# A change to a kernel

A Trainium2 kernel in Tile. Each change is traced through the code before it is run; then its result is given, and at the end why.

## The inputs

From the reference program:

~~~python
kernel_name = 'mk_xattn_seq_d4_seqx_r4_b4bd35'
~~~

The reference program's inputs, by name, type and shape:

~~~text
x: float32 [4, 512, 512]
ctx_2048: float32 [4, 512, 512]
mask_Bx1xSxS2_ff0: float32 [4, 1, 512, 512]
mask_BxS2_ik0: int32 [4, 512]
L0_xattn_Wq: float32 [512, 512]
L0_xattn_bq: float32 [512]
L0_xattn_Wk: float32 [512, 128]
L0_xattn_bk: float32 [128]
L0_xattn_Wv: float32 [512, 128]
L0_xattn_bv: float32 [128]
L0_xattn_Wo: float32 [512, 512]
L0_xattn_bo: float32 [512]
L0_xattn_gamma: float32 [512]
L0_xattn_beta: float32 [512]
L1_xattn_ln1_w: float32 [512]
L1_xattn_ln1_b: float32 [512]
L1_xattn_ln2_w: float32 [512]
L1_xattn_ln2_b: float32 [512]
L1_xattn_maa_x: float32 [512]
L1_xattn_maa_w: float32 [512]
L1_xattn_maa_k: float32 [512]
L1_xattn_maa_v: float32 [512]
L1_xattn_maa_r: float32 [512]
L1_xattn_maa_g: float32 [512]
L1_xattn_maa_w1: float32 [512, 160]
L1_xattn_maa_w2: float32 [5, 32, 512]
L1_xattn_time_decay: float32 [512]
L1_xattn_decay_w1: float32 [512, 64]
L1_xattn_decay_w2: float32 [64, 512]
L1_xattn_faaaa: float32 [32, 16, 1]
L1_xattn_Wr: float32 [512, 512]
L1_xattn_Wk: float32 [512, 512]
L1_xattn_Wv: float32 [512, 512]
L1_xattn_Wg: float32 [512, 512]
L1_xattn_Wo: float32 [512, 512]
L1_xattn_gn_w: float32 [512]
L1_xattn_gn_b: float32 [512]
L1_xattn_fmaa_k: float32 [512]
L1_xattn_fmaa_r: float32 [512]
L1_xattn_fWk: float32 [512, 512]
L1_xattn_fWr: float32 [512, 512]
L1_xattn_fWv: float32 [512, 512]
L2_xattn_ln1_w: float32 [512]
L2_xattn_ln1_b: float32 [512]
L2_xattn_ln2_w: float32 [512]
L2_xattn_ln2_b: float32 [512]
L2_xattn_maa_x: float32 [512]
L2_xattn_maa_w1: float32 [512, 160]
L2_xattn_maa_w2: float32 [5, 32, 512]
L2_xattn_maa_stack: float32 [5, 512]
L2_xattn_time_decay: float32 [512]
L2_xattn_decay_w1: float32 [512, 64]
L2_xattn_decay_w2: float32 [64, 512]
L2_xattn_faaaa: float32 [32, 16]
L2_xattn_Wr: float32 [512, 512]
L2_xattn_Wk: float32 [512, 512]
L2_xattn_Wv: float32 [512, 512]
L2_xattn_Wg: float32 [512, 512]
L2_xattn_Wo: float32 [512, 512]
L2_xattn_gn_w: float32 [512]
L2_xattn_gn_b: float32 [512]
L2_xattn_ffn_maa_k: float32 [512]
L2_xattn_ffn_maa_r: float32 [512]
L2_xattn_ffn_Wk: float32 [512, 512]
L2_xattn_ffn_Wr: float32 [512, 512]
L2_xattn_ffn_Wv: float32 [512, 512]
L3_xattn_q_w: float32 [512, 512]
L3_xattn_q_b: float32 [512]
L3_xattn_kv_w: float32 [512, 1024]
L3_xattn_kv_b: float32 [1024]
L3_xattn_out_w: float32 [512, 512]
L3_xattn_out_b: float32 [512]
L3_xattn_postnorm_w: float32 [512]
L3_xattn_mlp_w1: float32 [512, 2048]
L3_xattn_mlp_b1: float32 [2048]
L3_xattn_mlp_w2: float32 [2048, 512]
L3_xattn_mlp_b2: float32 [512]
~~~

## The kernel

This version passes the check below. Parts that the changes do not touch are left out, as marked.

~~~python
from contextlib import ExitStack
import concourse.bass as bass
import concourse.tile as tile
from concourse import mybir
from concourse._compat import with_exitstack
from concourse.masks import make_identity
F32 = mybir.dt.float32
I32 = mybir.dt.int32
AF = mybir.ActivationFunctionType
ALU = mybir.AluOpType
AX = mybir.AxisListType
PSUM = bass.MemoryType.PSUM
P = 128
B, L, C = 4, 512, 512
KC = C // P
LT = L // P
HS = 16
TS = 256
BUFS = {"mix": 4, "cx": 3}
NW = 4
NVEC = 15
(V_MAAX, V_MAA, V_DECAY, V_LN1W, V_LN1B, V_GNW, V_GNB, V_LN2W, V_LN2B, V_FK, V_FR) = (
# ... lines 23 to 25 left out
def tile_xattn_rwkv_perceiver(ctx: ExitStack, tc: tile.TileContext, t: dict, out: bass.AP):
    nc = tc.nc
    const = ctx.enter_context(tc.tile_pool(name="const", bufs=1))
    xpool = ctx.enter_context(tc.tile_pool(name="xres", bufs=1))
    wpool = ctx.enter_context(tc.tile_pool(name="w", bufs=NW))
    ident = const.tile([P, P], F32, name="ident")
    make_identity(nc, ident)
    mhalf = const.tile([P, TS // 4], F32, name="mhalf")
    nc.gpsimd.memset(mhalf, -0.5)
    def group_mask(n, name):
        g = P // n
        m = const.tile([P, n], F32, name=name)
        nc.gpsimd.memset(m, 1.0)
        nc.gpsimd.affine_select(
            out=m, in_=m, compare_op=ALU.is_ge, fill=0.0, base=0, pattern=[[-g, n]], channel_multiplier=1
        )
        nc.gpsimd.affine_select(
            out=m, in_=m, compare_op=ALU.is_ge, fill=0.0, base=g - 1, pattern=[[g, n]], channel_multiplier=-1
        )
        return m
    mask16 = group_mask(8, "mask16")
    xn = [[xpool.tile([P, C], F32, name=f"x_{b}_{lt}") for lt in range(LT)] for b in range(B)]
    def load_w(src, name):
        w = wpool.tile([P, KC, C], F32, tag="w", name=name)
        nc.sync.dma_start(w, src.rearrange("(k p) n -> p k n", p=P))
        return w
    def row_bcast(pool, src, n, name):
        r = pool.tile([P, n], F32, name=name)
        nc.sync.dma_start(r, src[None, :].to_broadcast([P, n]))
        return r
    def mm(ps, pairs):
        for i, (lhsT, rhs) in enumerate(pairs):
            nc.tensor.matmul(ps, lhsT, rhs, start=(i == 0), stop=(i == len(pairs) - 1))
    def inv_sqrt(pool, var, n, scale, eps, tag):
        r = pool.tile([P, n], F32, tag=tag, name=tag)
        nc.vector.tensor_scalar(r, var, scale, eps, ALU.mult, ALU.add)
        nc.gpsimd.tensor_tensor(r, r, mhalf[:, :n], ALU.pow)
        return r
    def layer_norm(pool, tiles, eps, dst):
        n = len(tiles)
        mv = pool.tile([P, n, 2], F32, tag="ln_mv", name="ln_mv")
        for i, x in enumerate(tiles):
            st = pool.tile([P, 6], F32, tag="ln_st", name="ln_st", bufs=2)
            nc.vector.bn_stats(st, x)
            nc.vector.bn_aggr(mv[:, i, :], st)
        rstd = inv_sqrt(pool, mv[:, :, 1], n, 1.0, eps, "ln_rs")
        for i, x in enumerate(tiles):
            nc.vector.tensor_scalar(dst[i], x, mv[:, i, 0:1], rstd[:, i : i + 1], ALU.subtract, ALU.mult)
    def layer0():
        NG, NKV, HD = 4, 8, 16
        NR = 4
        with (
            tc.tile_pool(name="l0c", bufs=1) as cp,
            tc.tile_pool(name="l0b", bufs=2) as bp,
            tc.tile_pool(name="l0s", bufs=2) as sp,
            tc.tile_pool(name="l0ps", bufs=6, space=PSUM) as ps_s,
            tc.tile_pool(name="l0pt", bufs=1, space=PSUM) as ps_t,
            tc.tile_pool(name="l0po", bufs=1, space=PSUM) as ps_o,
        ):
            wk = cp.tile([P, KC, P], F32, name="wk")
            nc.sync.dma_start(wk, t["L0_Wk"].rearrange("(k p) n -> p k n", p=P))
            bk = cp.tile([P, 1], F32, name="bk")
            nc.sync.dma_start(bk, t["L0_bk"][:, None])
            bq = cp.tile([P, NG], F32, name="bq")
            nc.sync.dma_start(bq, t["L0_bq"])
            wq = wv = wo = bv = bo = gamma = beta = None
            par = mask16.rearrange("p (r a) -> p a r", a=2)
            pm2 = cp.tile([P, 2], F32, name="pm2")
            nc.vector.tensor_reduce(pm2, par, AX.X, ALU.add)
            bkm = cp.tile([P, 2], F32, name="bkm")
            nc.vector.tensor_scalar(bkm, pm2, bk, None, ALU.mult)
            one2 = cp.tile([P, 2], F32, name="one2")
            first = ident.rearrange("p (r a c) -> p a r c", a=2, c=HD)[:, :, :, 0]
            nc.vector.tensor_reduce(one2, first, AX.X, ALU.add)
            for a in range(2):
                nc.vector.tensor_tensor(bkm[:, a : a + 1], bkm[:, a : a + 1], one2[:, 1 - a : 2 - a], ALU.add)
            nc.vector.tensor_scalar(bq, bq, 0.25, None, ALU.mult)
            mxs = cp.tile([P, 2, LT, P], F32, name="mxs")
            nc.gpsimd.memset(mxs, 0.0)
            st = {}
            def loads(b):
                nonlocal wq, wv, bv
                d = st[b] = {"q": [None] * NG, "nm": [None] * LT, "nmT": [None] * LT, "o2": None}
                cT = d["cT"] = bp.tile([P, KC, L], F32, tag="cT", name="cT", bufs=1)
                nc.sync.dma_start(cT, t["ctxT"][:, b * L : (b + 1) * L].rearrange("(k p) n -> p k n", p=P))
                yield
                if wq is None:
                    wq = load_w(t["L0_Wq"], "l0_wq")
                xT = d["xT"] = bp.tile([P, KC, L], F32, tag="xT", name="xT", bufs=1)
                nc.sync.dma_start(xT, t["xT"][:, b * L : (b + 1) * L].rearrange("(k p) n -> p k n", p=P))
                if wv is None:
                    wv = cp.tile([P, KC, P], F32, name="wv")
                    nc.sync.dma_start(wv, t["L0_Wv"].rearrange("(k p) n -> p k n", p=P))
                    bv = row_bcast(cp, t["L0_bv"], P, "bv")
                yield
            def mask(b, lt):
                nm = st[b]["nm"][lt] = bp.tile([P, L], F32, tag="nm", name="nm", bufs=5)
                nc.sync.dma_start(nm, t["mask0"][b, 0, lt * P : (lt + 1) * P, :])
            def residual(b):
                nonlocal wo, bo, gamma, beta
                if wo is None:
                    wo = load_w(t["L0_Wo"], "l0_wo")
                    bo = row_bcast(cp, t["L0_bo"], C, "bo")
                    gamma = row_bcast(cp, t["L0_gamma"], C, "gamma")
                    beta = row_bcast(cp, t["L0_beta"], C, "beta")
                for lt in range(LT):
                    nc.sync.dma_start(xn[b][lt], t["x"][b, lt * P : (lt + 1) * P, :])
            def keys(b):
                d = st[b]
                km = d["km"] = bp.tile([P, 2, L], F32, tag="km", name="km")
                pk = ps_s.tile([P, L], F32, tag="s", name="pk")
                mm(pk, [(wk[:, k, :], d["cT"][:, k, :]) for k in range(KC)])
                for a in range(2):
                    nc.scalar.activation(
                        km[:, a, :], pk, AF.Identity, bias=bkm[:, a : a + 1], scale=pm2[:, a : a + 1]
                    )
            def vals(b):
                d = st[b]
                vp = d["vp"] = bp.tile([P, LT, NKV, 2 * HD], F32, tag="vp", name="vp")
                nc.gpsimd.memset(vp, 0.0)
                nc.gpsimd.memset(vp[:, :, :, HD : HD + 1], 1.0)
                pv = ps_s.tile([P, LT, NKV, HD], F32, tag="s", name="pv")
                for s in range(LT):
                    mm(
                        pv[:, s].rearrange("p h d -> p (h d)"),
                        [(d["cT"][:, k, s * P : (s + 1) * P], wv[:, k, :]) for k in range(KC)],
                    )
                for s in range(LT):
                    nc.vector.tensor_tensor(
                        vp[:, s, :, :HD], pv[:, s], bv.rearrange("p (h d) -> p h d", d=HD), ALU.add
                    )
            def query(b, g):
                d = st[b]
                q = d["q"][g] = bp.tile([P, L], F32, tag="q", name="q", bufs=3)
                pq = ps_s.tile([P, L], F32, tag="s", name="pq")
                mm(pq, [(wq[:, k, g * P : (g + 1) * P], d["xT"][:, k, :]) for k in range(KC)])
                nc.scalar.activation(q, pq, AF.Identity, bias=bq[:, g : g + 1], scale=0.25)
            def maskT(b, s):
                d = st[b]
                pt = ps_s.tile([P, L], F32, tag="s", name="ptm")
                for lt in range(LT):
                    nc.tensor.transpose(pt[:, lt * P : (lt + 1) * P], d["nm"][lt][:, s * P : (s + 1) * P], ident)
                nmT = d["nmT"][s] = bp.tile([P, L], F32, tag="nmT", name="nmT", bufs=5)
                nc.scalar.copy(nmT, pt)
            def scores(u):
                b, g, a, lt = u
                d = st[b]
                ps = []
                for r in range(NR):
                    rs = slice(32 * r, 32 * r + 32)
                    psc = ps_s.tile([P, L], F32, tag="s", name="psc")
                    nc.tensor.matmul(
                        psc,
                        d["q"][g][rs, lt * P : (lt + 1) * P],
                        d["km"][rs, a, :],
                        start=True,
                        stop=True,
                        tile_position=(32 * r, 0),
                    )
                    ps.append(psc)
                for r in range(NR):
                    sc = sp.tile([P, L], F32, tag="sc", name="sc", bufs=2)
                    c = 32 * r + HD * (1 - a)
                    nc.vector.tensor_tensor_reduce(
                        sc, ps[r], d["nm"][lt], 1.0, -3.0e38, ALU.add, ALU.max, mxs[:, a, lt, c : c + 1]
                    )
            def lowered(u):
                b, g, a, _ = u
                d = st[b]
                pt = ps_t.tile([P, LT, P], F32, tag="t", name="pmx")
                for lt in range(LT):
                    nc.tensor.transpose(pt[:, lt, :], mxs[:, a, lt, :], ident)
                q2 = d["q2"] = sp.tile([P, L], F32, tag="q2", name="q2")
                nc.vector.tensor_tensor(q2, d["q"][g], pt.rearrange("p l q -> p (l q)"), ALU.subtract)
            def turned(u, s, aT):
                b, g, a, _ = u
                d = st[b]
                w = sp.tile([P, NR, L], F32, tag="aT", name="aT", bufs=5)
                aT.append(w)
                nmT = d["nmT"][s]
                n = 1
                for r in range(NR):
                    rs = slice(32 * r, 32 * r + 32)
                    pst = ps_s.tile([P, L], F32, tag="s", name="pst")
                    nc.tensor.matmul(
                        pst,
                        d["km"][rs, a, s * P : (s + 1) * P],
                        d["q2"][rs, :],
                        start=True,
                        stop=True,
                        tile_position=(32 * r, 0),
                    )
                    if r < n:
                        nc.vector.tensor_tensor(w[:, r, :], pst, nmT, ALU.add)
                    else:
                        nc.scalar.copy(w[:, r, :], pst)
                nc.gpsimd.tensor_tensor(
                    w[:, n:, :], w[:, n:, :], nmT[:, None, :].to_broadcast([P, NR - n, L]), ALU.add
                )
            def weights(s, aT):
                w = aT[s].rearrange("p r l -> p (r l)")
                nc.scalar.activation(w, w, AF.Exp)
            def values(u, aT, po, ss):
                b, g, a, _ = u
                for s in ss:
                    for r in range(NR):
                        nc.tensor.matmul(
                            po[32 * r : 32 * r + 32, :],
                            st[b]["vp"][:, s, 2 * r + a, :],
                            aT[s][:, r, :],
                            start=(s == 0),
                            stop=(s == LT - 1),
                            tile_position=(0, 32 * r),
                        )
            def outputs(u, po):
                b, g, a, _ = u
                d = st[b]
                o1 = sp.tile([P, L], F32, tag="o1", name="o1")
                nc.scalar.copy(o1, po)
                yield
                if d["o2"] is None:
                    d["o2"] = [
                        sp.tile([P, NR, 2, NG, HD], F32, tag="o2", name="o2", bufs=2 * LT) for _ in range(LT)
                    ]
                pn = ps_t.tile([P, LT, NR, 2 * HD], F32, tag="t", name="pn")
                for lt in range(LT):
                    nc.tensor.transpose(
                        pn[:, lt].rearrange("p r d -> p (r d)"), o1[:, lt * P : (lt + 1) * P], ident
                    )
                rs = sp.tile([P, LT, NR], F32, tag="rs", name="rs")
                nc.vector.reciprocal(rs, pn[:, :, :, HD])
                for lt in range(LT):
                    nc.vector.tensor_tensor(
                        d["o2"][lt][:, :, a, g, :],
                        pn[:, lt, :, :HD],
                        rs[:, lt, :, None].to_broadcast([P, NR, HD]),
                        ALU.mult,
                    )
            def finish(b, lt):
                o2 = st[b]["o2"][lt].rearrange("p r a g d -> p (r a g d)")
                pt = ps_t.tile([P, KC, P], F32, tag="t", name="pt2")
                for k in range(KC):
                    nc.tensor.transpose(pt[:, k, :], o2[:, k * P : (k + 1) * P], ident)
                y = sp.tile([P, KC, P], F32, tag="o1", name="o3")
                nc.scalar.copy(y, pt)
                yield
                pp = ps_s.tile([P, C], F32, tag="s", name="pp")
                mm(pp, [(y[:, k, :], wo[:, k, :]) for k in range(KC)])
                x = xn[b][lt]
                nc.gpsimd.tensor_tensor(x, x, bo, ALU.add)
                nc.vector.tensor_tensor(x, pp, x, ALU.add)
                yield
                layer_norm(sp, [x], 1e-6, [x])
                nc.gpsimd.tensor_tensor(x, x, gamma, ALU.mult)
                nc.gpsimd.tensor_tensor(x, x, beta, ALU.add)
            units = [(b, g, a, lt) for b in range(B) for g in range(NG) for a in range(2) for lt in range(LT)]
            NU = len(units) // B
            todo = {}
            def later(i, f, *args):
                todo.setdefault(i, []).append(lambda: f(*args))
            def values_of(u, aT, ss, box):
                if ss[0] == 0:
                    box.append(ps_o.tile([P, L], F32, tag="o", name="po"))
                values(u, aT, box[0], ss)
            def spread(i, gen):
                if next(gen, NU) is None:
                    later(i + 1, spread, i + 1, gen)
            for b in range(B):
                o = b * NU
                ld = loads(b)
                if b == 0:
                    for _ in ld:
                        pass
                    for lt in range(LT):
                        mask(b, lt)
                    keys(b)
                    query(b, 0)
                    vals(b)
                    for s in range(LT):
                        maskT(b, s)
                    later(0, residual, b)
                else:
                    later(o - 29, next, ld)
                    later(o - 10, next, ld)
                    later(o - 8, keys, b)
                    later(o - 6, vals, b)
                    later(o - 3, query, b, 0)
                    for s in range(LT):
                        later(o - 3 + s, mask, b, s)
                    for s in range(LT):
                        later(o + 2 + s, maskT, b, s)
                    later(o + 2, residual, b)
                for g in range(1, NG):
                    later(o + NG * 2 * g - 4, query, b, g)
                for lt in range(LT):
                    n = o + NU + 8 + 2 * lt + lt // 2
                    later(n, lambda n=n, b=b, lt=lt: spread(n, finish(b, lt)))
            for i in range(len(units) + 21):
                if i < len(units):
                    u = units[i]
                    scores(u)
                    if u[3] == LT - 1:
                        aT, box = [], []
                        later(i + 1, lowered, u)
                        for s in range(LT):
                            later(i + 2 + s, turned, u, s, aT)
                        for s in range(LT):
                            later(i + 3 + s, weights, s, aT)
                        later(i + 6, values_of, u, aT, (0, 1), box)
                        later(i + 7, values_of, u, aT, (2, 3), box)
                        later(i + 7, lambda i=i, u=u, box=box: spread(i + 7, outputs(u, box[0])))
                for f in todo.pop(i, []):
                    f()
    def recurrent():
        E = mybir.EngineType
        with tc.manual_schedule(engines={E.PE, E.DVE, E.Activation, E.Pool}):
            recurrent_layers()
    def recurrent_layers():
        NI = 4
        NT = TS // P
        units = [(li, b, hf) for li in (1, 2) for b in range(B) for hf in range(L // TS)]
        orders = {1: "wkvrg", 2: "kwvrg"}
        G = 2 * NI
        EARLY, SOON, MID, LATE = range(4)
        with (
            tc.tile_pool(name="rl", bufs=1) as lp,
            tc.tile_pool(name="rm", bufs=2) as mp,
            tc.tile_pool(name="rs", bufs=2) as sp,
            tc.tile_pool(name="rpv", bufs=1, space=PSUM) as pvr,
            tc.tile_pool(name="rpy", bufs=1, space=PSUM) as pyp,
            tc.tile_pool(name="rpp", bufs=3, space=PSUM) as pp,
        ):
            k32 = group_mask(32, "k32")
            ksel = lp.tile([P, 4, 32], F32, name="ksel")
            nc.vector.tensor_copy(ksel, k32[:, None, :].to_broadcast([P, 4, 32]))
            kself = ksel.rearrange("p a h -> p (a h)")
            g32 = lp.tile([P, 32], F32, name="g32")
            nc.vector.tensor_reduce(g32, ident.rearrange("p (a h) -> p h a", a=4), AX.X, ALU.add)
            gm32 = lp.tile([P, 32], F32, name="gm32")
            nc.vector.tensor_scalar(gm32, g32, 1.0 / HS, None, ALU.mult)
            vsel = lp.tile([P, 32, 4], F32, name="vsel")
            nc.vector.tensor_copy(vsel, g32[:, :, None].to_broadcast([P, 32, 4]))
            vself = vsel.rearrange("p h a -> p (h a)")
            gsel = lp.tile([P, 4, 32], F32, name="gsel")
            nc.vector.tensor_copy(gsel, g32[:, None, :].to_broadcast([P, 4, 32]))
            gself = gsel.rearrange("p a h -> p (a h)")
            gmean = lp.tile([P, P], F32, name="gmean")
            nc.vector.tensor_scalar(gmean, gself, 1.0 / HS, None, ALU.mult)
            W = [lp.tile([P, 8, TS + 1], F32, name=f"W{i}") for i in range(2)]
            for w_ in W:
                nc.gpsimd.memset(w_[:, :, 0:1], 0.0)
            rp = lp.tile([P, TS], F32, name="rp")
            nc.gpsimd.memset(rp, 0.0)
            stT = lp.tile([P, KC, B, 2], F32, name="stT")
            nc.sync.dma_start(stT, t["stT"].rearrange("(k p) b r -> p k b r", p=P))
            small = {}
            def load_small(li):
                n = f"L{li}_"
                d = small[li] = {}
                vec = d["vec"] = lp.tile([P, KC, NVEC], F32, tag="vec", name=n + "vec", bufs=2)
                nc.sync.dma_start(vec, t[n + "vec"].rearrange("(k p) v -> p k v", p=P))
                vk = d["vk"] = lp.tile([P, NI, NVEC], F32, tag="veck", name=n + "veck", bufs=2)
                nc.sync.dma_start(vk, t[n + "vec"].rearrange("(p i) v -> p i v", i=NI))
                u = d["u"] = lp.tile([P, NI], F32, tag="u", name=n + "u", bufs=2)
                nc.sync.dma_start(u, t[n + "u"].rearrange("h (a i) -> (h a) i", i=NI))
                vp = lp.tile([P, NI, NVEC], F32, tag="vecp", name=n + "vecp", bufs=1)
# ... lines 392 to 395 left out
                gn = d["gn"] = lp.tile([P, NI, 2], F32, tag="gnv", name=n + "gn", bufs=2)
                nc.vector.tensor_scalar(gn, vp[:, :, V_GNW : V_GNB + 1], 0.5, None, ALU.mult)
                w1 = d["w1"] = lp.tile([P, KC, 160], F32, tag="w1", name=n + "w1")
                nc.sync.dma_start(w1, t[n + "maa_w1"].rearrange("(k p) n -> p k n", p=P))
                w2 = d["w2"] = lp.tile([P, C], F32, tag="w2", name=n + "w2")
                nc.sync.dma_start(w2, t[n + "maa_w2"][0:4].rearrange("f d c -> (f d) c"))
                dw1 = d["dw1"] = lp.tile([P, KC, 64], F32, tag="dw1", name=n + "dw1")
                nc.sync.dma_start(dw1, t[n + "decay_w1"].rearrange("(k p) n -> p k n", p=P))
                dw2 = d["dw2"] = lp.tile([96, C], F32, tag="dw2", name=n + "dw2")
                nc.sync.dma_start(dw2[:64, :], t[n + "decay_w2"])
                nc.sync.dma_start(dw2[64:, :], t[n + "maa_w2"][4])
            def perm(w, i):
                return w.rearrange("p (m i) -> p i m", i=NI)[:, i]
            def flat(a):
                return a.rearrange("p a l -> p (a l)")
            def stats(tag, tiles):
                mv = sp.tile([P, NT, 2], F32, tag="mv_" + tag, name="ln_mv")
                for i, x in enumerate(tiles):
                    s6 = sp.tile([P, 6], F32, tag="ln_st", name="ln_st", bufs=4)
                    nc.vector.bn_stats(s6, x)
                    nc.vector.bn_aggr(mv[:, i, :], s6)
                nm = mv[:, :, 0]
                nc.vector.tensor_scalar(nm, nm, -1.0, None, ALU.mult)
                rstd = inv_sqrt(sp, mv[:, :, 1], NT, 1.0, 1e-5, "rs_" + tag)
                nc.gpsimd.tensor_tensor(nm, nm, rstd, ALU.mult)
                return nm, rstd
            def scaled(tag, tiles, nm, rstd):
                z = mp.tile([P, NT, C], F32, tag=tag, name="z", bufs=BUFS[tag])
                for i, x in enumerate(tiles):
                    nc.scalar.activation(
                        z[:, i], x, AF.Identity, bias=nm[:, i : i + 1], scale=rstd[:, i : i + 1]
                    )
                return z
            def turned(z, vec, xa, wi, bi):
                for k in range(0, KC, 2):
                    pt = pp.tile([P, 2, NT, P], F32, tag="p", name="ptn")
                    for a in range(2):
                        for i in range(NT):
                            nc.tensor.transpose(pt[:, a, i, :], z[:, i, (k + a) * P : (k + a + 1) * P], ident)
                    for a in range(2):
                        nc.scalar.activation(
                            xa[:, k + a, 1:],
                            pt[:, a].rearrange("p i l -> p (i l)"),
                            AF.Identity,
                            bias=vec[:, k + a, bi : bi + 1],
                            scale=vec[:, k + a, wi : wi + 1],
                        )
            st = {}
            def mixes(q):
                li, b, hf = units[q]
                n = f"L{li}_"
                if li not in small:
# ... lines 448 to 452 left out
                xa = mp.tile([P, KC, TS + 1], F32, tag="xa", name="xa", bufs=1)
                tiles = xn[b][hf * NT : (hf + 1) * NT]
                nm, rstd = stats("mix", tiles)
                yield -10, EARLY
                z = scaled("mix", tiles, nm, rstd)
                yield -9, EARLY
                turned(z, vec, xa, V_LN1W, V_LN1B)
                nc.scalar.copy(xa[:, :, 0], stT[:, :, b, 1] if hf == 0 else st[q - 1]["last"])
                last = d["last"] = sp.tile([P, KC], F32, tag="last", name="last")
# ... lines 462 to 464 left out
                sx = mp.tile([P, KC, TS], F32, tag="sx", name="sx", bufs=1)
                nc.gpsimd.tensor_tensor(sx, xa[:, :, :TS], cur, ALU.subtract)
                yield -9, LATE
                mix = mp.tile([P, KC, TS], F32, tag="mix", name="mixx", bufs=BUFS["mix"])
                for k in range(KC):
                    nc.vector.scalar_tensor_tensor(
                        mix[:, k], sx[:, k], vec[:, k, V_MAAX : V_MAAX + 1], cur[:, k], ALU.mult, ALU.add
                    )
                yield -8, EARLY
                th = sp.tile([P, 2, TS], F32, tag="th", name="th", bufs=1)
                pm = pp.tile([P, TS], F32, tag="p", name="pm")
                mm(pm, [(c["w1"][:, k, :P], mix[:, k, :]) for k in range(KC)])
                nc.scalar.activation(th[:, 0, :], pm, AF.Tanh)
                pm = pp.tile([P, TS], F32, tag="p", name="pm")
# ... lines 479 to 489 left out
                def second(pair):
                    for x in pair:
                        ms[x] = mp.tile([P, KC, TS], F32, tag="mix", name="mix_" + x, bufs=BUFS["mix"])
                    for k in range(0, KC, 2):
                        pms = {x: pp.tile([P, 2, TS], F32, tag="p", name="pmm") for x in pair}
# ... lines 495 to 512 left out
                def mixed(pair):
                    for x in pair:
                        nc.vector.tensor_tensor(ms[x], ms[x], sx, ALU.mult)
                        nc.gpsimd.tensor_tensor(ms[x], ms[x], cur, ALU.add)
                def product(x):
                    dst = d[x] = mp.tile(full, F32, tag="o_" + x, name="o_" + x)
                    wx = load_w(t[n + "W" + x], n + "w" + x)
                    for i in range(0, NI, 2):
                        pm = pp.tile([P, 2, TS], F32, tag="p", name="pm")
# ... lines 522 to 535 left out
                        if x == "g":
                            nc.scalar.activation(dst[:, i : i + 2, :], pm, AF.Tanh, scale=0.5)
                            gates.append((flat(dst[:, i : i + 2, :]), flat(pm)))
                            continue
                        nc.scalar.copy(dst[:, i : i + 2, :], pm)
# ... lines 541 to 553 left out
                pm = pp.tile([P, TS], F32, tag="p", name="pm")
                mm(pm[:64], [(c["dw1"][:, k], ms["w"][:, k, :]) for k in range(KC)])
                td = sp.tile([64, TS], F32, tag="td", name="td", bufs=1)
# ... lines 557 to 559 left out
                dst = d["w"] = mp.tile(full, F32, tag="o_w", name="o_w")
                for i in range(0, NI, 2):
                    pm = pp.tile([P, 2, TS], F32, tag="p", name="pm")
# ... lines 563 to 577 left out
                ruk = mp.tile(full, F32, tag="mix", name="ruk", bufs=BUFS["mix"])
                product("r")
                if hf == 0:
                    S = d["S"] = sp.tile([P, NI, HS], F32, tag="S", name="S")
# ... lines 582 to 588 left out
                for dst, pm in gates:
                    nc.vector.scalar_tensor_tensor(dst, dst, 1.0, pm, ALU.add, ALU.mult)
                nc.gpsimd.tensor_tensor(ruk, ruk, d["k"], ALU.mult)
                yield 0, EARLY
                pm = pp.tile([P, TS], F32, tag="p", name="al")
                mm(pm, [(kself, ruk[:, i, :]) for i in range(NI)])
                al = sp.tile([P, TS], F32, tag="al", name="al", bufs=1)
                nc.scalar.copy(al, pm)
                yield 0, LATE
                y = d["y"] = mp.tile(full, F32, tag="y", name="y")
                nc.gpsimd.tensor_tensor(y, d["v"], al[:, None, :].to_broadcast(full), ALU.mult)
            vrs = {}
            def repeated(q, e):
                vr = vrs[q, e] = pvr.tile([P, 4, 2, TS], F32, tag="vr", name="vr")
                v = st[q]["v"]
                for a in range(4):
                    rs = slice(32 * a, 32 * a + 32)
                    nc.tensor.matmul(
                        vr[:, a].rearrange("p f l -> p (f l)"),
                        vself[rs],
                        flat(v[rs, 2 * e : 2 * e + 2, :]),
                        start=True,
                        stop=True,
# ... lines 612 to 614 left out
            def begun(g):
                q, e, i = place(g)
                d = st[q]
                if units[q][2]:
                    d["S"] = st[q - 1]["S"]
                nc.scalar.activation(
                    W[g % 2][:, :, 1:], d["w"][:, i : i + 1, :].to_broadcast([P, 8, TS]), AF.Exp, scale=-1.0
                )
                kv = kvs[g] = mp.tile([P, 8, TS + 1], F32, tag="kv", name="kv")
                nc.scalar.copy(quarters(kv)[:, :, :, 0], states(q)[:, i, e])
            def place(g):
                q, j = divmod(g, G)
                return q, j // NI, j % NI
            def quarters(kv):
                return kv.rearrange("p (q f) l -> p q f l", f=2)
            def states(q):
                return st[q]["S"].rearrange("p i (q e f) -> p i e q f", e=2, f=2)
            def scan(g):
# ... lines 633 to 635 left out
                nc.vector.tensor_tensor(
                    kv[:, :, 1:],
                    vrs[q, e].rearrange("p q f l -> p (q f) l"),
                    d["k"][:, i : i + 1, :].to_broadcast(full),
                    ALU.mult,
                )
                nc.vector.tensor_tensor_scan(flat(kv), flat(W[g % 2]), flat(kv), 0.0, ALU.mult, ALU.add)
                nc.vector.tensor_tensor(
                    kv[:, :, :TS], kv[:, :, :TS], d["r"][:, i : i + 1, :].to_broadcast(full), ALU.mult
                )
            def summed(g):
                q, e, i = place(g)
                d = st[q]
                kv = kvs.pop(g)
                if units[q][2] == 0:
                    nc.scalar.copy(states(q)[:, i, e], quarters(kv)[:, :, :, TS])
                if i == 0:
                    d["py"] = pyp.tile([P, 2, TS], F32, tag="y", name="py")
# ... lines 654 to 662 left out
            def taken(g):
                q, e, i = place(g)
                ye = st[q]["y"][:, 2 * e : 2 * e + 2, :]
                nc.vector.tensor_tensor(ye, st[q]["py"], ye, ALU.add)
            def outputs(q):
                li, b, hf = units[q]
                n = f"L{li}_"
                c, d = small[li], st[q]
                y = d["y"]
                NQ = TS // 4
                full = [P, NI, TS]
                pm = pp.tile([P, TS], F32, tag="p", name="pmean")
                mm(pm, [(gmean, y[:, i, :]) for i in range(NI)])
                mean = sp.tile([P, TS], F32, tag="mean", name="mean", bufs=1)
                nc.scalar.copy(mean, pm)
                yield 9, LATE
                nc.vector.tensor_tensor(y, y, mean[:, None, :].to_broadcast(full), ALU.subtract)
                yield 10, EARLY
                sq = mp.tile(full, F32, tag="cx", name="sq", bufs=BUFS["cx"])
                nc.scalar.activation(sq, y, AF.Square)
                yield 10, SOON
                var = pp.tile([P, NQ], F32, tag="p", name="var")
# ... lines 685 to 694 left out
                yield 10, LATE
                rstd = inv_sqrt(sp, var, NQ, 1.0, 1e-5, "gn_rs")
                yield 12, LATE
                for a in range(4):
                    rs = slice(32 * a, 32 * a + 32)
                    nc.scalar.copy(rp[rs, NQ * a : NQ * a + NQ], rstd[rs])
                yield 13, EARLY
                pm = pp.tile([P, TS], F32, tag="p", name="pbc")
                mm(pm, [(gself, rp)])
                bc = sp.tile([P, TS], F32, tag="mean", name="bc", bufs=1)
                nc.scalar.copy(bc, pm)
                yield 13, LATE
                nc.vector.tensor_tensor(y, y, bc[:, None, :].to_broadcast(full), ALU.mult)
                yield 14, EARLY
                for i in range(NI):
                    nc.scalar.activation(
                        y[:, i, :], y[:, i, :], AF.Identity, bias=c["gn"][:, i, 1:2], scale=c["gn"][:, i, 0:1]
                    )
                nc.gpsimd.tensor_tensor(y, y, d["g"], ALU.mult)
                yield 15, MID
                wo = wpool.tile([P, NI, C], F32, tag="w", name=n + "wo")
# ... lines 716 to 720 left out
                for lt in range(NT):
                    pm = pp.tile([P, C], F32, tag="p", name="pm")
                    mm(pm, [(y[:, i, lt * P : (lt + 1) * P], wo[:, i, :]) for i in range(NI)])
                    pms.append(pm)
                yield 15, LATE
                for lt in range(NT):
                    x = xn[b][hf * NT + lt]
                    nc.vector.tensor_tensor(x, pms[lt], x, ALU.add)
            def channels(q):
                li, b, hf = units[q]
                n = f"L{li}_"
                vec, d = small[li]["vec"], st[q]
                xs = xn[b][hf * NT : (hf + 1) * NT]
                nm, rstd = stats("cx", xs)
                yield 21, EARLY
                z = scaled("cx", xs, nm, rstd)
                yield 22, EARLY
                xc = mp.tile([P, KC, TS + 1], F32, tag="xc", name="xc", bufs=1)
                turned(z, vec, xc, V_LN2W, V_LN2B)
                nc.scalar.copy(xc[:, :, 0], stT[:, :, b, 0] if hf == 0 else st[q - 1]["lastc"])
                last = d["lastc"] = sp.tile([P, KC], F32, tag="lastc", name="lastc")
# ... lines 742 to 744 left out
                sx = mp.tile([P, KC, TS], F32, tag="sxc", name="sxc", bufs=1)
                nc.gpsimd.tensor_tensor(sx, xc[:, :, :TS], cur, ALU.subtract)
                def shifted(name, i):
                    dst = mp.tile([P, KC, TS], F32, tag="cx", name=name, bufs=BUFS["cx"])
                    for k in range(KC):
                        nc.scalar.activation(dst[:, k], sx[:, k], AF.Copy, scale=vec[:, k, i : i + 1])
                    nc.gpsimd.tensor_tensor(dst, dst, cur, ALU.add)
                    return dst
                yield 23, EARLY
# ... lines 754 to 757 left out
                kk = mp.tile([P, KC, TS], F32, tag="cx", name="kk", bufs=BUFS["cx"])
                fk = load_w(t[n + "fWk"], n + "fk")
                for m in range(0, KC, 2):
                    pm = pp.tile([P, 2, TS], F32, tag="p", name="pm")
# ... lines 762 to 769 left out
                for lt in range(NT):
                    pr = pp.tile([P, C], F32, tag="p", name="pr")
                    mm(pr, [(xr[:, k, lt * P : (lt + 1) * P], fr[:, k, :]) for k in range(KC)])
                    prs.append(pr)
                for lt in range(NT):
                    nc.scalar.activation(rr[:, lt], prs[lt], AF.Tanh, scale=0.5)
# ... lines 776 to 778 left out
                for lt in range(NT):
                    ls = slice(lt * P, (lt + 1) * P)
                    pv = pp.tile([P, C], F32, tag="p", name="pv")
                    mm(pv, [(kk[:, k, ls], fv[:, k, :]) for k in range(KC)])
                    pvs.append(pv)
                yield 26, LATE
                for lt in range(NT):
                    nc.vector.scalar_tensor_tensor(rr[:, lt], rr[:, lt], 1.0, pvs[lt], ALU.add, ALU.mult)
                yield 27, LATE
                for lt in range(NT):
                    nc.gpsimd.tensor_tensor(xs[lt], xs[lt], rr[:, lt], ALU.add)
            steps = {}
            def follow(q, at, gen):
                g, ph = at
                steps.setdefault((G * q + g, ph), []).append((q, gen))
            for q in range(len(units)):
                follow(q, (-11, LATE), mixes(q))
                follow(q, (9, EARLY), outputs(q))
                follow(q, (19, LATE), channels(q))
            end = G * len(units)
            for g in range(-11, end + 28):
                if g == -1:
# ... lines 801 to 805 left out
                if 0 <= g < end:
                    scan(g)
                for ph in (EARLY, SOON, MID, LATE):
                    for q, gen in steps.pop((g, ph), ()):
                        at = next(gen, None)
# ... lines 811 to 816 left out
    def layer3():
        NH, HD, N = 16, 32, 2 * L
        NB = N // P
        NR = 4
        T2 = 2 * P
        with (
            tc.tile_pool(name="l3c", bufs=1) as cp,
            tc.tile_pool(name="l3b", bufs=1) as bp,
            tc.tile_pool(name="l3s", bufs=2) as sp,
            tc.tile_pool(name="l3ps", bufs=4, space=PSUM) as ps_s,
            tc.tile_pool(name="l3pt", bufs=2, space=PSUM) as ps_t,
            tc.tile_pool(name="l3po", bufs=1, space=PSUM) as ps_o,
        ):
            cols = cp.tile([P, KC, 3], F32, name="cols3")
            nc.sync.dma_start(cols, t["L3_cols"].rearrange("(k p) v -> p k v", p=P))
            nc.vector.tensor_scalar(cols[:, :, 0], cols[:, :, 0], -1.0 / HD, None, ALU.mult)
            vb = cp.tile([P, KC], F32, name="vb")
            nc.sync.dma_start(vb, t["L3_vb"].rearrange("(k p) -> p k", p=P))
            ob = row_bcast(cp, t["L3_ob"], C, "ob")
            b1 = cp.tile([P, 4 * KC], F32, name="b1")
# ... lines 837 to 839 left out
            def begin(b):
                d = st[b]
                cT = d["cT"] = bp.tile([P, KC, L], F32, tag="cT", name="cT")
                nc.sync.dma_start(cT, t["ctxT"][:, b * L : (b + 1) * L].rearrange("(k p) n -> p k n", p=P))
                mi = bp.tile([P, L], I32, tag="mi", name="mi")
                nc.sync.dma_start(mi, t["mask3"][b : b + 1, :].to_broadcast([P, L]))
                nm = d["nm"] = bp.tile([P, 2, L], F32, tag="nm", name="nm", bufs=2)
                nc.vector.tensor_scalar(nm[:, 0], mi, 0.0, 1e30, ALU.is_equal, ALU.mult)
                nc.gpsimd.memset(nm[:, 1], 0.0)
                xT = d["xT"] = bp.tile([P, KC, L], F32, tag="xT", name="xT")
                for k in range(KC):
                    pt = ps_s.tile([P, L], F32, tag="s", name="ptx")
# ... lines 852 to 856 left out
            def prep(b, m):
# ... lines 858 to 860 left out
                for x in "qkv":
                    w3[x] = bp.tile([P, KC, P], F32, tag="w3" + x, name="w3" + x, bufs=2)
                    nc.sync.dma_start(w3[x], t["L3_W" + x][:, ms].rearrange("(k p) n -> p k n", p=P))
                q = d["q", m] = bp.tile([P, L], F32, tag="q", name="q", bufs=2)
                pm = ps_s.tile([P, L], F32, tag="s", name="pq")
# ... lines 866 to 868 left out
                kT = d["k", m] = bp.tile([P, 2, L], F32, tag="kT", name="kT", bufs=2)
                v = d["v", m] = bp.tile([P, NB, P], F32, tag="v", name="v", bufs=2)
                for a, src in enumerate((d["cT"], d["xT"])):
                    pm = ps_s.tile([P, L], F32, tag="s", name="pk")
# ... lines 873 to 875 left out
                    pm = ps_s.tile([P, LT, P], F32, tag="s", name="pv")
# ... lines 877 to 880 left out
            def scores(g, a):
                b, m, lt = g
                d = st[b]
                if a == 0:
                    d["mx"] = sp.tile([P, 2, NR], F32, tag="mx", name="mx", bufs=3)
                    d["sm"] = sp.tile([P, NR], F32, tag="sm", name="sm", bufs=3)
                    d["sc"] = [sp.tile([P, 2, L], F32, tag="sc", name="sc", bufs=8) for _ in range(NR)]
                mx = d["mx"]
                ps = []
                for r in range(NR):
                    rs = slice(32 * r, 32 * r + 32)
                    psc = ps_s.tile([P, L], F32, tag="s", name="psc")
                    nc.tensor.matmul(
                        psc,
                        d["q", m][rs, lt * P : (lt + 1) * P],
                        d["k", m][rs, a, :],
                        start=True,
                        stop=True,
                        tile_position=(32 * r, 0),
                    )
                    ps.append(psc)
                for r in range(NR):
                    nc.vector.tensor_tensor_reduce(
                        d["sc"][r][:, a, :],
                        ps[r],
                        d["nm"][:, a, :],
                        1.0,
                        mx[:, 0, r : r + 1] if a else 3.0e38,
                        ALU.add,
                        ALU.min,
                        mx[:, a, r : r + 1],
                    )
            def weights(g):
                d = st[g[0]]
                mx, sm, scs = d["mx"], d["sm"], d["sc"]
                rs = sp.tile([P, NR], F32, tag="rs", name="rs", bufs=3)
                for r in range(NR):
                    sc = scs[r].rearrange("p a l -> p (a l)")
                    nc.scalar.activation(
                        sc, sc, AF.Exp, bias=mx[:, 1, r : r + 1], scale=-1.0, accum_out=sm[:, r : r + 1]
                    )
                    nc.vector.reciprocal(rs[:, r : r + 1], sm[:, r : r + 1])
                    nc.gpsimd.tensor_scalar(sc, sc, rs[:, r : r + 1], 0.0, ALU.mult, ALU.add)
                return scs
            def turned(g, scs, ss, po):
                for s in ss:
                    pt = ps_t.tile([P, NR, P], F32, tag="t", name="pt")
                    for r in range(NR):
                        nc.tensor.transpose(pt[:, r, :], scs[r][:, s // LT, s % LT * P : (s % LT + 1) * P], ident)
                    aT = sp.tile([P, NR, P], F32, tag="aT", name="aT", bufs=6)
                    if s > 4:
                        nc.vector.tensor_copy(aT, pt)
                    else:
                        nc.scalar.copy(aT, pt)
                    sums.append((g, s, aT, po))
            sums = []
            def values():
                for g, s, aT, po in sums:
                    b, m, lt = g
                    v = st[b]["v", m]
                    for r in range(NR):
                        nc.tensor.matmul(
                            po[32 * r : 32 * r + 32, :],
                            v[:, s, 32 * r : 32 * r + 32],
                            aT[:, r, :],
                            start=(s == 0),
                            stop=(s == NB - 1),
                            tile_position=(0, 32 * r),
                        )
                    if s == NB - 1:
                        attended(g, po)
                sums.clear()
            def attended(g, po):
                b, m, lt = g
                d = st[b]
                if "y" not in d:
                    d["y"] = bp.tile([P, KC, L], F32, tag="y", name="y")
                nc.scalar.activation(d["y"][:, m, lt * P : (lt + 1) * P], po, AF.Identity, bias=vb[:, m : m + 1])
            def finish(b):
# ... lines 960 to 963 left out
                for lt in range(LT):
                    pm = ps_s.tile([P, C], F32, tag="s", name="pout")
                    mm(pm, [(y[:, k, lt * P : (lt + 1) * P], wo[:, k, :]) for k in range(KC)])
                    x = xn[b][lt]
                    ao = sp.tile([P, C], F32, tag="ao", name="ao", bufs=4)
                    nc.vector.tensor_tensor(ao, pm, ob, ALU.add)
                    nc.vector.tensor_tensor(ao, ao, x, ALU.add)
                    sq = sp.tile([P, C], F32, tag="sq", name="sq", bufs=1)
                    ss = sp.tile([P, 1], F32, tag="ss", name="ss")
# ... lines 973 to 978 left out
                for h in range(L // T2):
                    nT = bp.tile([P, KC, T2], F32, tag="nT", name="nT", bufs=2)
                    for k in range(0, KC, 2):
                        pt = ps_s.tile([P, 2, 2, P], F32, tag="s", name="ptn")
# ... lines 983 to 997 left out
                for h in range(L // T2):
                    nT = nTs[h]
                    for j in range(4):
                        m1 = load_w(t["L3_W1"][:, j * C : (j + 1) * C], f"l3_m1_{j}")
                        hT = bp.tile([P, KC, T2], F32, tag="hT", name="hT", bufs=2)
                        for m in range(0, KC, 2):
                            pm = ps_s.tile([P, 2, T2], F32, tag="s", name="ph")
# ... lines 1005 to 1013 left out
                        for i in range(2):
                            lt = 2 * h + i
                            pm = ps_s.tile([P, C], F32, tag="s", name="po2")
# ... lines 1017 to 1021 left out
            def chain(*gens):
                for x in gens:
                    yield from x
            def piece(*gens):
                return any(next(x, NB) is None for x in gens)
# ... lines 1027 to 1032 left out
            for i, g in enumerate(groups + [None]):
# ... lines 1034 to 1045 left out
                if old:
                    po = ps_o.tile([P, P], F32, tag="o", name="po", bufs=2)
# ... lines 1048 to 1110 left out
def kernel(**inputs):
# ... lines 1112 to 1116 left out
    for name, a in _layout({k: np.asarray(v) for k, v in inputs.items()}).items():
        arrays[f"in_{name}"] = a
        aps[name] = nc.dram_tensor(f"in_{name}", a.shape, mybir.dt.from_np(a.dtype), kind="ExternalInput").ap()
    out = nc.dram_tensor("out", (B, L, C), F32, kind="ExternalOutput").ap()
# ... lines 1121 to 1125 left out
~~~

## The check

Each version is built for the chip and then run in the instruction-level simulator with its race detector on. The run must end, and the outputs must be finite and agree with the reference within bounds. A version can fail by a data race, a semaphore race, a deadlock, NaN or inf, wrong values, a read of memory that it has not written, or a refusal by the build. The simulator fills memory that was never written with NaN and refuses most reads of bytes that still belong to an earlier tile. Tile gives a tile its slot at its first write; tiles of one tag take their slots in the order in which the code first writes them, while other ready work may be reordered; a deadlock over slots is found when the kernel is built. The race detector takes semaphore waits and drains, with what follows from them, as order. Queue order serves between TensorE's matmuls and transposes, except in the row-tile case below; on another engine it does not order a compute instruction's write after an earlier compute instruction's read, whatever the distance. It also counts as data races, when nothing orders them, two engines on one PSUM bank and 32-partition quadrant, reads included; two matmuls from different row tiles of one tiling mode into one bank and quadrant; and two Pool instructions in which different Q7 cores both read or both write the same 16 partitions, the cores being counted from each operand's start partition. A wait on an engine's compute instruction covers its earlier compute instructions. Most reads of SBUF or PSUM bytes last written under another tensor's name are refused, padding included.

## Change 1, to the kernel above

~~~diff
--- before.py
+++ after.py
@@ -195,7 +195,7 @@
                 pt = ps_t.tile([P, LT, P], F32, tag="t", name="pmx")
                 for lt in range(LT):
                     nc.tensor.transpose(pt[:, lt, :], mxs[:, a, lt, :], ident)
-                q2 = d["q2"] = sp.tile([P, L], F32, tag="q2", name="q2")
+                q2 = d["q2", a] = sp.tile([P, L], F32, tag="q2", name="q2")
                 nc.vector.tensor_tensor(q2, d["q"][g], pt.rearrange("p l q -> p (l q)"), ALU.subtract)
             def turned(u, s, aT):
                 b, g, a, _ = u
@@ -210,7 +210,7 @@
                     nc.tensor.matmul(
                         pst,
                         d["km"][rs, a, s * P : (s + 1) * P],
-                        d["q2"][rs, :],
+                        d["q2", a][rs, :],
                         start=True,
                         stop=True,
                         tile_position=(32 * r, 0),
@@ -242,16 +242,17 @@
                 d = st[b]
                 o1 = sp.tile([P, L], F32, tag="o1", name="o1")
                 nc.scalar.copy(o1, po)
-                yield
+                yield 1, PIECE
+                pn = ps_t.tile([P, LT, NR, 2 * HD], F32, tag="t", name="pn")
+                for lt in range(LT):
+                    nc.tensor.transpose(
+                        pn[:, lt].rearrange("p r d -> p (r d)"), o1[:, lt * P : (lt + 1) * P], ident
+                    )
+                yield 0, LAST
                 if d["o2"] is None:
                     d["o2"] = [
                         sp.tile([P, NR, 2, NG, HD], F32, tag="o2", name="o2", bufs=2 * LT) for _ in range(LT)
                     ]
-                pn = ps_t.tile([P, LT, NR, 2 * HD], F32, tag="t", name="pn")
-                for lt in range(LT):
-                    nc.tensor.transpose(
-                        pn[:, lt].rearrange("p r d -> p (r d)"), o1[:, lt * P : (lt + 1) * P], ident
-                    )
                 rs = sp.tile([P, LT, NR], F32, tag="rs", name="rs")
                 nc.vector.reciprocal(rs, pn[:, :, :, HD])
                 for lt in range(LT):
@@ -262,34 +263,45 @@
                         ALU.mult,
                     )
             def finish(b, lt):
+                x = xn[b][lt]
+                nc.gpsimd.tensor_tensor(x, x, bo, ALU.add)
                 o2 = st[b]["o2"][lt].rearrange("p r a g d -> p (r a g d)")
                 pt = ps_t.tile([P, KC, P], F32, tag="t", name="pt2")
                 for k in range(KC):
                     nc.tensor.transpose(pt[:, k, :], o2[:, k * P : (k + 1) * P], ident)
                 y = sp.tile([P, KC, P], F32, tag="o1", name="o3")
                 nc.scalar.copy(y, pt)
-                yield
+                yield 2, PIECE
                 pp = ps_s.tile([P, C], F32, tag="s", name="pp")
                 mm(pp, [(y[:, k, :], wo[:, k, :]) for k in range(KC)])
-                x = xn[b][lt]
-                nc.gpsimd.tensor_tensor(x, x, bo, ALU.add)
+                yield 0, LAST
                 nc.vector.tensor_tensor(x, pp, x, ALU.add)
-                yield
-                layer_norm(sp, [x], 1e-6, [x])
+                yield 1, LAST
+                mv = sp.tile([P, 2], F32, tag="ln_mv", name="ln_mv")
+                s6 = sp.tile([P, 6], F32, tag="ln_st", name="ln_st")
+                nc.vector.bn_stats(s6, x)
+                nc.vector.bn_aggr(mv, s6)
+                rstd = inv_sqrt(sp, mv[:, 1:2], 1, 1.0, 1e-6, "ln_rs")
+                yield 1, LAST
+                nc.vector.tensor_scalar(x, x, mv[:, 0:1], rstd, ALU.subtract, ALU.mult)
                 nc.gpsimd.tensor_tensor(x, x, gamma, ALU.mult)
                 nc.gpsimd.tensor_tensor(x, x, beta, ALU.add)
+            EXP, PIECE, TURN, LAST = range(4)
             units = [(b, g, a, lt) for b in range(B) for g in range(NG) for a in range(2) for lt in range(LT)]
             NU = len(units) // B
             todo = {}
-            def later(i, f, *args):
-                todo.setdefault(i, []).append(lambda: f(*args))
+            def later(i, ph, f, *args):
+                todo.setdefault((i, ph), []).append(lambda: f(*args))
+            def spread(i, gen):
+                at = next(gen, None)
+                if at:
+                    later(i + at[0], at[1], spread, i + at[0], gen)
             def values_of(u, aT, ss, box):
                 if ss[0] == 0:
                     box.append(ps_o.tile([P, L], F32, tag="o", name="po"))
                 values(u, aT, box[0], ss)
-            def spread(i, gen):
-                if next(gen, NU) is None:
-                    later(i + 1, spread, i + 1, gen)
+            def outputs_of(i, u, box):
+                spread(i, outputs(u, box[0]))
             for b in range(B):
                 o = b * NU
                 ld = loads(b)
@@ -300,42 +312,40 @@
                         mask(b, lt)
                     keys(b)
                     query(b, 0)
-                    vals(b)
+                    later(0, PIECE, vals, b)
                     for s in range(LT):
-                        maskT(b, s)
-                    later(0, residual, b)
+                        later(1 + s, PIECE, maskT, b, s)
                 else:
-                    later(o - 29, next, ld)
-                    later(o - 10, next, ld)
-                    later(o - 8, keys, b)
-                    later(o - 6, vals, b)
-                    later(o - 3, query, b, 0)
+                    later(o - 29, LAST, next, ld)
+                    later(o - 10, LAST, next, ld)
+                    later(o - 8, PIECE, keys, b)
+                    later(o - 6, PIECE, vals, b)
+                    later(o - 2, PIECE, query, b, 0)
                     for s in range(LT):
-                        later(o - 3 + s, mask, b, s)
-                    for s in range(LT):
-                        later(o + 2 + s, maskT, b, s)
-                    later(o + 2, residual, b)
+                        later(o - 4 + s, LAST, mask, b, s)
+                        later(o + 2 + s, PIECE, maskT, b, s)
+                later(o + 2, LAST, residual, b)
                 for g in range(1, NG):
-                    later(o + NG * 2 * g - 4, query, b, g)
+                    later(o + 8 * g - 4, PIECE, query, b, g)
                 for lt in range(LT):
-                    n = o + NU + 8 + 2 * lt + lt // 2
-                    later(n, lambda n=n, b=b, lt=lt: spread(n, finish(b, lt)))
-            for i in range(len(units) + 21):
+                    n = o + NU + (12, 14, 16, 20)[lt]
+                    later(n, PIECE, lambda n=n, b=b, lt=lt: spread(n, finish(b, lt)))
+            for i in range(len(units) + 26):
                 if i < len(units):
                     u = units[i]
                     scores(u)
                     if u[3] == LT - 1:
                         aT, box = [], []
-                        later(i + 1, lowered, u)
+                        later(i + 1, EXP, lowered, u)
                         for s in range(LT):
-                            later(i + 2 + s, turned, u, s, aT)
-                        for s in range(LT):
-                            later(i + 3 + s, weights, s, aT)
-                        later(i + 6, values_of, u, aT, (0, 1), box)
-                        later(i + 7, values_of, u, aT, (2, 3), box)
-                        later(i + 7, lambda i=i, u=u, box=box: spread(i + 7, outputs(u, box[0])))
-                for f in todo.pop(i, []):
-                    f()
+                            later(i + 2 + s, TURN, turned, u, s, aT)
+                            later(i + 3 + s, EXP, weights, s, aT)
+                        later(i + 6, PIECE, values_of, u, aT, (0, 1), box)
+                        later(i + 8, PIECE, values_of, u, aT, (2, 3), box)
+                        later(i + 9, EXP, outputs_of, i + 9, u, box)
+                for ph in (EXP, PIECE, TURN, LAST):
+                    for f in todo.pop((i, ph), []):
+                        f()
     def recurrent():
         E = mybir.EngineType
         with tc.manual_schedule(engines={E.PE, E.DVE, E.Activation, E.Pool}):
~~~

### Trace

1. The hunks, in order.
- `lowered`/`turned`: the dict key `"q2"` becomes `("q2", a)`. Tag `q2` is unchanged (2 slots).
- `outputs`: the `pn` transposes (PSUM tag `t`, 1 slot) move before the `o2` creation, and two tuple yields are added.
- `finish`: `x + bo` on Pool moves to the front. `layer_norm` is written out with `mv` [P,2], `s6` and `rstd`, in four resumed stages.
- `later`/`spread`: `todo` is keyed by (tick, phase), with phases EXP, PIECE, TURN, LAST. `outputs_of` is new.
- Schedule: the ticks of `vals`, `maskT`, `mask`, `query`, `residual`, `finish`, `values_of` and `outputs` change. The loop runs `len(units) + 26` ticks.

2. Key `("q2", a)`. For a group ending at unit i, `lowered` runs at i+1 EXP and `turned` s=0..3 at i+2..i+5 TURN. The next group's `lowered` runs at i+5 EXP, before the first group's last `turned`. Does it replace the entry? Consecutive groups alternate `a` (units are ordered b, g, a, lt), so the keys differ, and a new batch has its own `st[b]`. Two q2 tiles are live at i+5. The third comes at i+9 EXP, after the first's last read at i+5. Two slots suffice.

3. `spread` and lost callbacks. `todo.pop((i, ph), [])` detaches a list, so a callback added to the phase being run, or to an earlier phase of that tick, would be lost. `yield 0, LAST` is reached from PIECE in both generators, so it lands in a phase still to come. The other yields move forward by 1 or 2 ticks. `(0, LAST)` is a non-empty tuple, so `if at:` holds. The phase names are assigned before any generator is resumed.

4. End of the loop. There are 4·4·2·4 = 128 units and NU = 32. Ticks run 0..153. The last `finish` (b=3, lt=3) starts at 96+32+20 = 148, does its matmuls and add at 150, its statistics at 151 and the normalisation at 152. The last unit's `outputs` run at 136 and 137. Nothing is left over in `todo`.

5. `po` (tag `o`, 1 slot). For i=3, `values_of` (0,1) runs at 9 PIECE and (2,3) at 11 PIECE; `nc.scalar.copy(o1, po)` runs at 12 EXP. The next group creates `po` at 13 PIECE, after that copy. `box[0]` is filled at tick 9, before its use at 12. Both pairs use s=0 for `start` and s=3 for `stop`, so the accumulation flags are unchanged.

6. `aT` (5 slots). Group i writes at i+2..i+5 TURN, each tile exponentiated one tick later at EXP. Tiles 0 and 1 end at i+6 PIECE, tiles 2 and 3 at i+8 PIECE. The next group takes the fifth slot at i+6 TURN, then old tile 0's at i+7, tile 1's at i+8, and tile 2's at i+9. The group after that takes tile 3's at i+10. Every release stands earlier in code than the write that needs it.

7. Tag `t` (1 slot, one bank). Since i is 3 mod 4, `pmx` occurs at ticks 0 mod 4 in EXP and is read in the same call. `pn` is written at ticks 1 mod 4 in PIECE and read in LAST of that tick. `pt2` starts at o+44, o+46, o+48, o+52, none of them 1 mod 4, and is copied in the same call. Does anything take the slot between `pn`'s write and read? TURN uses only tag `s`. No overlap.

8. Tag `o1` (2 slots), shared by `o1` and `o3`. `o1` lives from a 0 mod 4 tick's EXP to the next tick's PIECE. Call the `finish` tiles y0..y3, created at o+44, o+46, o+48, o+52 and read two ticks later.
- At o+44, o1 and y0 are live: two.
- At o+46 PIECE, the `finish` of lt=1 was registered before y0's continuation, so y1 is written first: y0 and y1, two.
- At o+48, EXP creates an o1 in y0's slot. In PIECE, `finish` of lt=2 precedes y1's continuation, so y2 wants a third slot while y1 and o1 are live.

9. Is that a deadlock? The y2 copy needs y1 released, that is `mm(pp, [(y[:, k, :], wo[:, k, :]) ...])` for lt=1. Those matmuls read y1 and `wo` and write `pp` under tag `s`. No `s` tile stands between y2 and `pp`, and earlier `s` tiles are drained by work earlier than y2's copy. TensorE reaches the matmuls after `pt2`'s transposes, which wait only for `pmx`. So y1's release does not depend on y2, even with each engine kept in code order.
The o1 release would depend on it, since `pn` at o+49 needs `pt2`'s slot. But y1 is released first, y2 takes that slot, `pt2` is drained, and `pn` follows. Alternating slots also give y1's slot to y2. At o+52 only o1 and y3 are live, y2 having ended at o+50. It costs a stall, not a cycle. For b=3 no units run that late.

10. Masks. `nm` has 5 slots. `mask` runs at o-4+s LAST. s=0 takes the spare; s=1 at o-3 takes old nm[0], last read by `scores(o-4)`; s=2 and s=3 follow with old nm[1] and nm[2]. New nm[3] arrives at o-1 and is first read at o+2 by `maskT`. `st[b]` exists from o-29. `maskT` at o+2+s precedes `turned` at o+5+s. Its s=1 tile at o+3 replaces old nmT[0], last read at o+1 TURN. For b=0, `maskT` runs at 1..4 and `turned` at 5..8.

11. Inputs. For b=0 `vals` runs at tick 0 and the next `cT` load at 3 LAST, so `cT` is read first. `vp` is first needed at 9. `query` at o-2 precedes `scores(o)`; `xT` was loaded at o-10 LAST, after the previous batch's last query at o-12. `q` has 3 slots: group g ends at `lowered`, o+8g+8, and its slot is wanted again no earlier than o+8g+20. For a new batch the query lands two ticks later than that pattern.

12. `finish` values. `o2` gets its last part at o+41 LAST and is first transposed at o+44. `residual` at o+2 sets `wo`, `bo`, `gamma`, `beta` and x long before. x+bo, +pp, statistics, normalisation, gamma and beta keep the former arithmetic. `mv[:, 0:1]` and `rstd` are fp32 [P,1] operands, so they share a dtype as the Trainium skill's VectorE page requires. The Pool operands are all SBUF. Statistics run at 47, 49, 51, 55 and the normalisation one tick later, so one `mv` is live at a time.

13. PSUM: 6+1+1 = 8 banks as before. `pp` is held from PIECE to LAST across TURN, leaving five `s` slots for `pst`. These are drained tile by tile by DVE and ACT without waiting on `pp`. `ln_mv` and `ln_st` do not grow.

14. Weighing. No write is missing, no key collides and no callback is lost. The riskiest access is y2's first write at o+48, which wants a third slot of a two-slot tag. It is closed by lt=1's `mm(pp, ...)`, which frees y1 without needing y2. The forecast is a pass, with a slot deadlock as the remaining risk.

Verdict before the run: it passes the check (chance of passing: 85 in 100).

### Result

The version passed the check.

## Why change 1 passed

A near version produced NaN or inf:

~~~text
NonfiniteError: dt.float32@aT_437_set:[[2048, 128], [1, 2048]]_acted has 30669 nonfinite elements, 11.699295043945313%
~~~

From that version to this one:

~~~diff
--- before.py
+++ after.py
@@ -196,5 +196,5 @@
                 for lt in range(LT):
                     nc.tensor.transpose(pt[:, lt, :], mxs[:, a, lt, :], ident)
-                q2 = d["q2"] = sp.tile([P, L], F32, tag="q2", name="q2")
+                q2 = d["q2", a] = sp.tile([P, L], F32, tag="q2", name="q2")
                 nc.vector.tensor_tensor(q2, d["q"][g], pt.rearrange("p l q -> p (l q)"), ALU.subtract)
             def turned(u, s, aT):
@@ -211,5 +211,5 @@
                         pst,
                         d["km"][rs, a, s * P : (s + 1) * P],
-                        d["q2"][rs, :],
+                        d["q2", a][rs, :],
                         start=True,
                         stop=True,
@@ -313,7 +313,7 @@
                     keys(b)
                     query(b, 0)
-                    vals(b)
+                    later(0, PIECE, vals, b)
                     for s in range(LT):
-                        maskT(b, s)
+                        later(1 + s, PIECE, maskT, b, s)
                 else:
                     later(o - 29, LAST, next, ld)
~~~

The weak place is tick i+5. `later(i + 1, EXP, lowered, u)` for the next group (last unit i+4) runs there in EXP, while `later(i + 2 + s, TURN, turned, u, s, aT)` with s=3 runs there in TURN. The code's rule is `for ph in (EXP, PIECE, TURN, LAST)`: the next group's `lowered` goes first.

Under the single key `d["q2"]`, within one batch, it rebinds the entry before the old group's last `turned` reads it. With `d["q2", a]`, neighbouring groups alternate a, so the old tile stays named. The third tile comes at i+9, after the read at i+5, so two slots suffice.

The near version multiplied the s=3 slice of `km[rs, a, ...]` by the other a's q2. That q2 carries its maximum on the other parity's row, so the proper maximum was not subtracted, and likely `nc.scalar.activation(w, w, AF.Exp)` overflowed. The message fits: a [128, 2048] `aT` with suffix `_acted` and 30669 nonfinite elements. It does not name q2.

In the kernel before the change one list served each tick: `turned` s=3 was appended at i, the next `lowered` at i+4, so the read came first. The near diff also moves `vals` and `maskT`; neither move was run alone.

On a chip. No chip run of this version is shown, and a pass in the simulator leaves that open.

The trace in hindsight. Step 2 decided it: it set `lowered` at i+5 EXP against the last `turned` at i+5 TURN, and closed the question by the alternating a in the key. The near version's message bears that out. The pass settles the doubt of steps 8 and 9 in the check: the third `o1`-tag tile at o+48 makes no deadlock when built. It also settles the mask, `aT` and PSUM slot counts of steps 6, 7 and 10. No deciding step rested on left-out lines. Step 14 gave y2 as the riskiest access; the near run shows the q2 name was a real danger too, which step 2 had already closed.

To carry over. When a software-pipelined schedule is regrouped into phases, check for each value passed through a Python dict whether the next group's producer now runs before the last consumer in the same tick; Tile orders accesses to the tile named, not to the one intended.
